# First-pair scheduling: the order of the SP queue's start-up loads and stores, and the Vector engine's share of the second chunk's layer-0 products

A Trainium2 kernel in raw Bass, reviewed for correctness before it was run.

## The reference

~~~python
import numpy as np
import jax
import jax.numpy as jnp
def _softmax(x, axis=-1):
    return jax.nn.softmax(x, axis=axis)
def _gelu(x):
    return jax.nn.gelu(x, approximate=True)
def _silu(x):
    return jax.nn.silu(x)
def _sigmoid(x):
    return jax.nn.sigmoid(x)
def _layernorm(x, axis=-1, eps=1e-05):
    m = jnp.mean(x, axis=axis, keepdims=True)
    v = jnp.var(x, axis=axis, keepdims=True)
    return (x - m) / jnp.sqrt(v + eps)
def _scatter_add(tgt, idx, src, axis=0):
    return tgt.at[idx].add(src)
def _segment_sum(src, seg, n):
    return jax.ops.segment_sum(src, seg, n)
kernel_name = 'mk_dlrm_tower_d1_rec_r8_fc60b7'
def setup_inputs(seed: int=0):
    np.random.seed(seed)
    _w = jnp.asarray
    def _rec_inputs():
        import jax
        import jax.numpy as jnp
        _tk = jax.random.key(seed)
        dense_ctx = jax.random.normal(jax.random.fold_in(_tk, 190), (512, 16), jnp.float32)
        ids = jnp.stack([jax.random.randint(jax.random.fold_in(_tk, 200 + f), (512,), 0, v, jnp.int32) for f, v in enumerate([1250, 1000, 1250, 125000, 1250, 1000, 12500, 1000, 12500, 1000, 1250, 1250, 1000, 1000, 125000, 1250, 1250, 1000, 1250, 1250, 1000, 1250, 12500, 125000, 125000, 1250, 1000, 1000, 125000, 125000, 1000, 12500, 125000, 12500, 1250, 1000, 12500, 125000, 12500])], axis=1)
        tbl_0 = 0.05 * jax.random.normal(jax.random.fold_in(_tk, 500 + 0), (1250, 16), jnp.float32)
        tbl_1 = 0.05 * jax.random.normal(jax.random.fold_in(_tk, 500 + 1), (1000, 16), jnp.float32)
        tbl_2 = 0.05 * jax.random.normal(jax.random.fold_in(_tk, 500 + 2), (1250, 16), jnp.float32)
        tbl_3 = 0.05 * jax.random.normal(jax.random.fold_in(_tk, 500 + 3), (125000, 16), jnp.float32)
        tbl_4 = 0.05 * jax.random.normal(jax.random.fold_in(_tk, 500 + 4), (1250, 16), jnp.float32)
        tbl_5 = 0.05 * jax.random.normal(jax.random.fold_in(_tk, 500 + 5), (1000, 16), jnp.float32)
        tbl_6 = 0.05 * jax.random.normal(jax.random.fold_in(_tk, 500 + 6), (12500, 16), jnp.float32)
        tbl_7 = 0.05 * jax.random.normal(jax.random.fold_in(_tk, 500 + 7), (1000, 16), jnp.float32)
        tbl_8 = 0.05 * jax.random.normal(jax.random.fold_in(_tk, 500 + 8), (12500, 16), jnp.float32)
        tbl_9 = 0.05 * jax.random.normal(jax.random.fold_in(_tk, 500 + 9), (1000, 16), jnp.float32)
        tbl_10 = 0.05 * jax.random.normal(jax.random.fold_in(_tk, 500 + 10), (1250, 16), jnp.float32)
        tbl_11 = 0.05 * jax.random.normal(jax.random.fold_in(_tk, 500 + 11), (1250, 16), jnp.float32)
        tbl_12 = 0.05 * jax.random.normal(jax.random.fold_in(_tk, 500 + 12), (1000, 16), jnp.float32)
        tbl_13 = 0.05 * jax.random.normal(jax.random.fold_in(_tk, 500 + 13), (1000, 16), jnp.float32)
        tbl_14 = 0.05 * jax.random.normal(jax.random.fold_in(_tk, 500 + 14), (125000, 16), jnp.float32)
        tbl_15 = 0.05 * jax.random.normal(jax.random.fold_in(_tk, 500 + 15), (1250, 16), jnp.float32)
        tbl_16 = 0.05 * jax.random.normal(jax.random.fold_in(_tk, 500 + 16), (1250, 16), jnp.float32)
        tbl_17 = 0.05 * jax.random.normal(jax.random.fold_in(_tk, 500 + 17), (1000, 16), jnp.float32)
        tbl_18 = 0.05 * jax.random.normal(jax.random.fold_in(_tk, 500 + 18), (1250, 16), jnp.float32)
        tbl_19 = 0.05 * jax.random.normal(jax.random.fold_in(_tk, 500 + 19), (1250, 16), jnp.float32)
        tbl_20 = 0.05 * jax.random.normal(jax.random.fold_in(_tk, 500 + 20), (1000, 16), jnp.float32)
        tbl_21 = 0.05 * jax.random.normal(jax.random.fold_in(_tk, 500 + 21), (1250, 16), jnp.float32)
        tbl_22 = 0.05 * jax.random.normal(jax.random.fold_in(_tk, 500 + 22), (12500, 16), jnp.float32)
        tbl_23 = 0.05 * jax.random.normal(jax.random.fold_in(_tk, 500 + 23), (125000, 16), jnp.float32)
        tbl_24 = 0.05 * jax.random.normal(jax.random.fold_in(_tk, 500 + 24), (125000, 16), jnp.float32)
        tbl_25 = 0.05 * jax.random.normal(jax.random.fold_in(_tk, 500 + 25), (1250, 16), jnp.float32)
        tbl_26 = 0.05 * jax.random.normal(jax.random.fold_in(_tk, 500 + 26), (1000, 16), jnp.float32)
        tbl_27 = 0.05 * jax.random.normal(jax.random.fold_in(_tk, 500 + 27), (1000, 16), jnp.float32)
        tbl_28 = 0.05 * jax.random.normal(jax.random.fold_in(_tk, 500 + 28), (125000, 16), jnp.float32)
        tbl_29 = 0.05 * jax.random.normal(jax.random.fold_in(_tk, 500 + 29), (125000, 16), jnp.float32)
        tbl_30 = 0.05 * jax.random.normal(jax.random.fold_in(_tk, 500 + 30), (1000, 16), jnp.float32)
        tbl_31 = 0.05 * jax.random.normal(jax.random.fold_in(_tk, 500 + 31), (12500, 16), jnp.float32)
        tbl_32 = 0.05 * jax.random.normal(jax.random.fold_in(_tk, 500 + 32), (125000, 16), jnp.float32)
        tbl_33 = 0.05 * jax.random.normal(jax.random.fold_in(_tk, 500 + 33), (12500, 16), jnp.float32)
        tbl_34 = 0.05 * jax.random.normal(jax.random.fold_in(_tk, 500 + 34), (1250, 16), jnp.float32)
        tbl_35 = 0.05 * jax.random.normal(jax.random.fold_in(_tk, 500 + 35), (1000, 16), jnp.float32)
        tbl_36 = 0.05 * jax.random.normal(jax.random.fold_in(_tk, 500 + 36), (12500, 16), jnp.float32)
        tbl_37 = 0.05 * jax.random.normal(jax.random.fold_in(_tk, 500 + 37), (125000, 16), jnp.float32)
        tbl_38 = 0.05 * jax.random.normal(jax.random.fold_in(_tk, 500 + 38), (12500, 16), jnp.float32)
        _rk = jax.random.fold_in(_tk, 7)
        W_top1 = 0.0606339 * jax.random.normal(jax.random.fold_in(_tk, 801), (272, 512), jnp.float32)
        W_top2 = 0.0441942 * jax.random.normal(jax.random.fold_in(_tk, 802), (512, 256), jnp.float32)
        W_top3 = 0.0625 * jax.random.normal(jax.random.fold_in(_tk, 803), (256, 1), jnp.float32)
        b_top1 = jnp.zeros((512,), jnp.float32)
        b_top2 = jnp.zeros((256,), jnp.float32)
        return (dense_ctx, ids, tbl_0, tbl_1, tbl_2, tbl_3, tbl_4, tbl_5, tbl_6, tbl_7, tbl_8, tbl_9, tbl_10, tbl_11, tbl_12, tbl_13, tbl_14, tbl_15, tbl_16, tbl_17, tbl_18, tbl_19, tbl_20, tbl_21, tbl_22, tbl_23, tbl_24, tbl_25, tbl_26, tbl_27, tbl_28, tbl_29, tbl_30, tbl_31, tbl_32, tbl_33, tbl_34, tbl_35, tbl_36, tbl_37, tbl_38, W_top1, b_top1, W_top2, b_top2, W_top3)
    dense_ctx, ids, tbl_0, tbl_1, tbl_2, tbl_3, tbl_4, tbl_5, tbl_6, tbl_7, tbl_8, tbl_9, tbl_10, tbl_11, tbl_12, tbl_13, tbl_14, tbl_15, tbl_16, tbl_17, tbl_18, tbl_19, tbl_20, tbl_21, tbl_22, tbl_23, tbl_24, tbl_25, tbl_26, tbl_27, tbl_28, tbl_29, tbl_30, tbl_31, tbl_32, tbl_33, tbl_34, tbl_35, tbl_36, tbl_37, tbl_38, W_top1, b_top1, W_top2, b_top2, W_top3 = _rec_inputs()
    def _L0_rec_setup():
        import jax, jax.numpy as jnp
        import numpy as np
        B, F, D = (1024, 39, 16)
        HIDDEN = [128, 128, 128]
        def _cin(x, Ws, bs):
            F0 = x.shape[1]
            h = x
            outs = []
            n = len(Ws)
            for i, (W, b) in enumerate(zip(Ws, bs)):
                L = W.shape[-1]
                Fk = h.shape[1]
                Wr = W.reshape(F0, Fk, L)
                z = jnp.einsum('bfd,bgd->bfgd', x, h)
                cur = jax.nn.relu(jnp.einsum('bfgd,fgl->bld', z, Wr) + b[None, :, None])
                if i != n - 1:
                    h = cur[:, :L // 2]
                    direct = cur[:, L // 2:]
                else:
                    direct = cur
                outs.append(direct)
            return jnp.concatenate(outs, axis=1).sum(-1)
        key = jax.random.key(seed)
        ks = jax.random.split(key, 8)
        x = jax.random.normal(ks[0], (B, F, D), dtype=jnp.float32)
        field_nums = [F]
        Ws, bs = ([], [])
        for i, L in enumerate(HIDDEN):
            fan_in = field_nums[0] * field_nums[-1]
            lim = np.sqrt(6.0 / fan_in)
            Ws.append(jax.random.uniform(ks[1 + i], (fan_in, L), jnp.float32, -lim, lim))
            bs.append(jnp.zeros((L,), jnp.float32))
            field_nums.append(L // 2)
        return {'x': x, 'W0': Ws[0], 'W1': Ws[1], 'W2': Ws[2], 'b0': bs[0], 'b1': bs[1], 'b2': bs[2]}
    _L0_rec_all = _L0_rec_setup()
    _L0_rec_in = {k: v for k, v in _L0_rec_all.items() if k in ('W0', 'W1', 'W2', 'b0', 'b1', 'b2')}
    del _L0_rec_all
    return {'dense_ctx': dense_ctx, 'ids': ids, 'tbl_0': tbl_0, 'tbl_1': tbl_1, 'tbl_2': tbl_2, 'tbl_3': tbl_3, 'tbl_4': tbl_4, 'tbl_5': tbl_5, 'tbl_6': tbl_6, 'tbl_7': tbl_7, 'tbl_8': tbl_8, 'tbl_9': tbl_9, 'tbl_10': tbl_10, 'tbl_11': tbl_11, 'tbl_12': tbl_12, 'tbl_13': tbl_13, 'tbl_14': tbl_14, 'tbl_15': tbl_15, 'tbl_16': tbl_16, 'tbl_17': tbl_17, 'tbl_18': tbl_18, 'tbl_19': tbl_19, 'tbl_20': tbl_20, 'tbl_21': tbl_21, 'tbl_22': tbl_22, 'tbl_23': tbl_23, 'tbl_24': tbl_24, 'tbl_25': tbl_25, 'tbl_26': tbl_26, 'tbl_27': tbl_27, 'tbl_28': tbl_28, 'tbl_29': tbl_29, 'tbl_30': tbl_30, 'tbl_31': tbl_31, 'tbl_32': tbl_32, 'tbl_33': tbl_33, 'tbl_34': tbl_34, 'tbl_35': tbl_35, 'tbl_36': tbl_36, 'tbl_37': tbl_37, 'tbl_38': tbl_38, 'W_top1': W_top1, 'b_top1': b_top1, 'W_top2': W_top2, 'b_top2': b_top2, 'W_top3': W_top3, 'L0_rec_W0': _L0_rec_in['W0'], 'L0_rec_W1': _L0_rec_in['W1'], 'L0_rec_W2': _L0_rec_in['W2'], 'L0_rec_b0': _L0_rec_in['b0'], 'L0_rec_b1': _L0_rec_in['b1'], 'L0_rec_b2': _L0_rec_in['b2']}
def reference(dense_ctx, ids, tbl_0, tbl_1, tbl_2, tbl_3, tbl_4, tbl_5, tbl_6, tbl_7, tbl_8, tbl_9, tbl_10, tbl_11, tbl_12, tbl_13, tbl_14, tbl_15, tbl_16, tbl_17, tbl_18, tbl_19, tbl_20, tbl_21, tbl_22, tbl_23, tbl_24, tbl_25, tbl_26, tbl_27, tbl_28, tbl_29, tbl_30, tbl_31, tbl_32, tbl_33, tbl_34, tbl_35, tbl_36, tbl_37, tbl_38, W_top1, b_top1, W_top2, b_top2, W_top3, L0_rec_W0, L0_rec_W1, L0_rec_W2, L0_rec_b0, L0_rec_b1, L0_rec_b2):
    import jax
    import jax.numpy as jnp
    def _L0_rec_ref(x, W0, W1, W2, b0, b1, b2):
        import jax, jax.numpy as jnp
        import numpy as np
        B, F, D = (1024, 39, 16)
        HIDDEN = [128, 128, 128]
        def _cin(x, Ws, bs):
            F0 = x.shape[1]
            h = x
            outs = []
            n = len(Ws)
            for i, (W, b) in enumerate(zip(Ws, bs)):
                L = W.shape[-1]
                Fk = h.shape[1]
                Wr = W.reshape(F0, Fk, L)
                z = jnp.einsum('bfd,bgd->bfgd', x, h)
                cur = jax.nn.relu(jnp.einsum('bfgd,fgl->bld', z, Wr) + b[None, :, None])
                if i != n - 1:
                    h = cur[:, :L // 2]
                    direct = cur[:, L // 2:]
                else:
                    direct = cur
                outs.append(direct)
            return jnp.concatenate(outs, axis=1).sum(-1)
        return _cin(x, [W0, W1, W2], [b0, b1, b2])
    e = jnp.stack([tbl_0[ids[:, 0]], tbl_1[ids[:, 1]], tbl_2[ids[:, 2]], tbl_3[ids[:, 3]], tbl_4[ids[:, 4]], tbl_5[ids[:, 5]], tbl_6[ids[:, 6]], tbl_7[ids[:, 7]], tbl_8[ids[:, 8]], tbl_9[ids[:, 9]], tbl_10[ids[:, 10]], tbl_11[ids[:, 11]], tbl_12[ids[:, 12]], tbl_13[ids[:, 13]], tbl_14[ids[:, 14]], tbl_15[ids[:, 15]], tbl_16[ids[:, 16]], tbl_17[ids[:, 17]], tbl_18[ids[:, 18]], tbl_19[ids[:, 19]], tbl_20[ids[:, 20]], tbl_21[ids[:, 21]], tbl_22[ids[:, 22]], tbl_23[ids[:, 23]], tbl_24[ids[:, 24]], tbl_25[ids[:, 25]], tbl_26[ids[:, 26]], tbl_27[ids[:, 27]], tbl_28[ids[:, 28]], tbl_29[ids[:, 29]], tbl_30[ids[:, 30]], tbl_31[ids[:, 31]], tbl_32[ids[:, 32]], tbl_33[ids[:, 33]], tbl_34[ids[:, 34]], tbl_35[ids[:, 35]], tbl_36[ids[:, 36]], tbl_37[ids[:, 37]], tbl_38[ids[:, 38]]], axis=1)
    z = _L0_rec_ref(e, L0_rec_W0, L0_rec_W1, L0_rec_W2, L0_rec_b0, L0_rec_b1, L0_rec_b2)
    z = z.reshape(z.shape[0], -1)
    h = jnp.concatenate([z, dense_ctx], axis=1)
    h = jnp.maximum(h @ W_top1 + b_top1, 0.0)
    h = jnp.maximum(h @ W_top2 + b_top2, 0.0)
    y = h @ W_top3
    return y
_drawn_inputs = setup_inputs
def setup_inputs(seed=0):
    import zlib
    import numpy as np
    out = dict(_drawn_inputs(seed))
    spreads = {'b_top1': (0.0, 2.0),
     'b_top2': (0.0, 2.0),
     'L0_rec_b0': (0.0, 0.331),
     'L0_rec_b1': (0.0, 0.487),
     'L0_rec_b2': (0.0, 0.8)}
    factors = {'tbl_0': 8.0,
     'tbl_1': 8.0,
     'tbl_2': 8.0,
     'tbl_3': 8.0,
     'tbl_4': 8.0,
     'tbl_5': 8.0,
     'tbl_6': 8.0,
     'tbl_7': 8.0,
     'tbl_8': 8.0,
     'tbl_9': 8.0,
     'tbl_10': 8.0,
     'tbl_11': 8.0,
     'tbl_12': 8.0,
     'tbl_13': 8.0,
     'tbl_14': 8.0,
     'tbl_15': 8.0,
     'tbl_16': 8.0,
     'tbl_17': 8.0,
     'tbl_18': 8.0,
     'tbl_19': 8.0,
     'tbl_20': 8.0,
     'tbl_21': 8.0,
     'tbl_22': 8.0,
     'tbl_23': 8.0,
     'tbl_24': 8.0,
     'tbl_25': 8.0,
     'tbl_26': 8.0,
     'tbl_27': 8.0,
     'tbl_28': 8.0,
     'tbl_29': 8.0,
     'tbl_30': 8.0,
     'tbl_31': 8.0,
     'tbl_32': 8.0,
     'tbl_33': 8.0,
     'tbl_34': 8.0,
     'tbl_35': 8.0,
     'tbl_36': 8.0,
     'tbl_37': 8.0,
     'tbl_38': 8.0,
     'L0_rec_W0': 8.0,
     'L0_rec_W1': 5.653,
     'L0_rec_W2': 4.807,
     'dense_ctx': 8.0}
    for name, (base, spread) in spreads.items():
        noise = np.random.default_rng([zlib.crc32(name.encode()), seed]).standard_normal(out[name].shape)
        drawn = base * np.exp(spread * noise) if base else spread * noise
        out[name] = jnp.asarray(drawn.astype(out[name].dtype))
    for name, factor in factors.items():
        out[name] = (out[name] * factor).astype(out[name].dtype)
    return out
~~~

## The kernel before

This version passed the check below.

~~~python
from contextlib import ExitStack
from itertools import cycle
import concourse.bass as bass
import concourse.mybir as mybir
F32 = mybir.dt.float32
F32R = mybir.dt.float32r
I32 = mybir.dt.int32
ALU = mybir.AluOpType
ACT = mybir.ActivationFunctionType
AX_X = mybir.AxisListType.X
P = 128
F = 39
D = 16
B = 512
CB = 32
CN = CB * D
CHUNKS = B // CB
PAIRS = CHUNKS // 2
HALF = 64
L = 128
OFFS = 20
J0 = 3
R0 = J0 * F
T0 = -(-OFFS // J0)
R0_LAST = (OFFS - J0 * (T0 - 1)) * F
T1 = -(-F // 2)
G = 4
H = 2
NG1 = -(-T1 // G)
K0 = -(-T0 // H)
XROWS = 59
NG = 10
GF = P // CB
DOUBLE = 2
C_RING = 4
HL_RING = 2
BY_POOL = {1: (1,), 2: (1, 3)}
POOLS = sum(len(g) for g in BY_POOL.values())
SPLITS = 2 * NG1 - POOLS
TOP = 512
TOP2 = 256
DENSE = 16
def build(nc, table, ids, bases, w0a, w0b, w1s, w1f, w2s, w2f, biases, denseT, wt1, bt1, wt2, bt2, wt3, out):
    ctx = ExitStack()
    with ctx:
        def sb(name, shape, dt=F32):
            return ctx.enter_context(nc.sbuf_tensor(name, shape, dt))
        def bank(name):
            return ctx.enter_context(nc.psum_tensor(name, [P, CN], F32))
        def sem(name):
            return ctx.enter_context(nc.semaphore(name))
        xT = [nc.dram_tensor(f"xT{q}", [XROWS, CN], F32, kind="Internal") for q in range(2)]
        pre_dram = nc.dram_tensor("pre_dram", [P, TOP // P * B], F32, kind="Internal")
        ids_sb = sb("ids_sb", [P, CHUNKS * NG], I32)
        bases_sb = sb("bases_sb", [P, NG], I32)
        rows_sb = sb("rows_sb", [P, 2, NG], I32)
        emb = sb("emb", [P, 2, NG, D])
        xa = sb("xa", [R0, CN])
        xb = sb("xb", [R0, T0, CN])
        xrep = sb("xrep", [P, NG1 + DOUBLE, G, CN])
        zf = sb("zf", [P, C_RING, H, CN])
        hl = sb("hl", [P, HL_RING, 2, H, CN], F32R)
        z0 = sb("z0", [R0, 2, H, CN])
        hl0 = sb("hl0", [R0, K0, 2, H, CN], F32R)
        zb = sb("zb", [P, H, CN])
        hlb = sb("hlb", [P, 2, H, CN], F32R)
        w0_sb = sb("w0_sb", [R0, 2, T0, L], F32R)
        w1_sb = sb("w1_sb", [P, 2, NG1, H, L], F32R)
        w2_sb = sb("w2_sb", [P, 2, NG1, H, L], F32R)
        w1f_sb = sb("w1f_sb", [P, NG1, H, L])
        w2f_sb = sb("w2f_sb", [P, NG1, H, L])
        bias_sb = sb("bias_sb", [P, 3])
        direct01 = sb("direct01", [P, 2, CN])
        direct2 = sb("direct2", [P, CN])
        sums01 = sb("sums01", [P, B])
        sums2 = sb("sums2", [P, B])
        wt3_sb = sb("wt3_sb", [P, TOP2 // P])
        bt1_sb = sb("bt1_sb", [P, TOP // P])
        bt2_sb = sb("bt2_sb", [P, TOP2 // P])
        zf_flat = zf[:].rearrange("p r h n -> p (r h n)")
        NW = NG1 * H * L
        w1_in_sb = zf_flat[:, 0:NW]
        w2_in_sb = zf_flat[:, NW:2 * NW]
        w0f = zf_flat[0:R0, 2 * NW:2 * NW + T0 * L]
        w0_in1 = z0[:, 1].rearrange("p h n -> p (h n)")[:, 0:T0 * L]
        w0f_tiles = w0f.rearrange("p (t l) -> p t l", l=L)
        z_first = [z0[:, 0], z0[:, 1], zb[0:R0], zf[0:R0, 0]]
        xr = [xrep[:, n].rearrange("p g n -> p (g n)") for n in range(DOUBLE)]
        wt1_sb = xr[0][:, 0:2 * TOP].rearrange("p (k m) -> p k m", m=TOP)
        wt2_sb = xr[0][:, 2 * TOP:2 * TOP + TOP // P * TOP2].rearrange("p (k m) -> p k m", m=TOP2)
        pre_sb = xr[1].rearrange("p (m b) -> p m b", b=B)
        xr1 = [xrep[:, DOUBLE + n].rearrange("p g n -> p (g n)") for n in range(DOUBLE)]
        pre_first = xr1[0].rearrange("p (m b) -> p m b", b=B)
        wt1d_sb = xr1[1][0:DENSE, 0:TOP]
        dense_sb = xr1[1][0:DENSE, TOP:TOP + B]
        top1 = zf_flat[:, 0:TOP // P * B].rearrange("p (m b) -> p m b", b=B)
        top2 = zf_flat[:, TOP // P * B:(TOP + TOP2) // P * B].rearrange("p (m b) -> p m b", b=B)
        y_sb = zf_flat[0:1, (TOP + TOP2) // P * B:((TOP + TOP2) // P + 1) * B]
        w_whole = [w0f, w1_in_sb, w2_in_sb]
        w_parts = [[w0_sb[:, s].rearrange("p t l -> p (t l)") for s in range(2)]]
        w_parts += [[w[:, s].rearrange("p g h l -> p (g h l)") for s in range(2)] for w in (w1_sb, w2_sb)]
        acc = [bank("acc0"), bank("acc1")]
        h1 = bank("h1")
        h2 = bank("h2")
        zs = ctx.enter_context(nc.psum_tensor("zs", [P, 2, H, CN], F32))
        top_banks = [h1, acc[1], zs[:, 0, 0, :], zs[:, 0, 1, :]]
        ids_in = sem("ids_in")
        small_in = sem("small_in")
        w0_in = sem("w0_in")
        w12_in = sem("w12_in")
        top_in = sem("top_in")
        dense_in = sem("dense_in")
        dense_done = sem("dense_done")
        pre_left = sem("pre_left")
        pre_stored = sem("pre_stored")
        top_sum = sem("top_sum")
        top_small_in = sem("top_small_in")
        w_step = sem("w_step")
        w_hi = sem("w_hi")
        rows_ready = sem("rows_ready")
        gathers_begun = sem("gathers_begun")
        copies_begun = sem("copies_begun")
        gathered = [sem(f"gathered{q}") for q in range(2)]
        xT_written = [sem(f"xT_written{q}") for q in range(2)]
        x0_loaded = sem("x0_loaded")
        x0_first = [sem("x0_first0"), sem("x0_first1")]
        xrep_loaded = [sem(f"xrep_loaded{g}") for g in range(NG1 + DOUBLE)]
        zf_made = sem("zf_made")
        zf_free = sem("zf_free")
        zs_made = sem("zs_made")
        hi_made = sem("hi_made")
        lo_made = sem("lo_made")
        hl_free = sem("hl_free")
        z00_made = sem("z00_made")
        z0_made = sem("z0_made")
        hi0_made = sem("hi0_made")
        lo0_made = sem("lo0_made")
        hl0_free = sem("hl0_free")
        zb_made = sem("zb_made")
        hib_made = sem("hib_made")
        lob_made = sem("lob_made")
        hlb_free = sem("hlb_free")
        h1_ready = sem("h1_ready")
        h2_ready = sem("h2_ready")
        direct01_ready = sem("direct01_ready")
        direct2_ready = sem("direct2_ready")
        sums01_done = sem("sums01_done")
        sums2_done = sem("sums2_done")
        top_done = sem("top_done")
        top_relu = sem("top_relu")
        y_done = sem("y_done")
        y_out = sem("y_out")
        block = ctx.enter_context(nc.Block())
        def group(layer, c, g):
            return c * (2 * NG1) + ((layer - 1) * NG1 + g)
        def pools_before(layer, g):
            return (len(BY_POOL[1]) if layer == 2 else 0) + sum(1 for b in BY_POOL[layer] if b < g)
        def split_group(layer, c, g):
            return c * SPLITS + ((layer - 1) * NG1 + g - pools_before(layer, g))
        def pool_group(layer, c, g):
            return c * POOLS + pools_before(layer, g)
        def over_pairs(eng, pair):
            pair(0, True, False)
            with eng.Fori(1, PAIRS - 1) as i:
                pair(i, False, False)
            pair(PAIRS - 1, False, True)
        def split_half(g):
            return 1 if g == NG1 - 1 else 0
        def xrep_loads(g):
            return 3 if g == NG1 - 1 else 2
        def known(c, *values):
            return isinstance(c, int) and c in values
        def xrep_slot(q, g):
            return q * DOUBLE + g if g < DOUBLE else g + DOUBLE
        def tiles0(k):
            return min(H, T0 - H * k)
        def product0(eng, k, dst):
            n = tiles0(k)
            made = z0_made if k else z00_made
            eng.tensor_tensor(dst[:, 0:n, :], xb[:, H * k:H * k + n, :],
                              xa[:].unsqueeze(1).to_broadcast([R0, n, CN]), ALU.mult).then_inc(made, 1)
        def rest0(eng, c, k):
            n = tiles0(k)
            eng.wait_ge(hi0_made, (c - 1) * K0 + (k + 1))
            eng.tensor_tensor(hl0[:, k, 1, 0:n, :], z0[:, k % 2, 0:n, :], hl0[:, k, 0, 0:n, :].bitcast(F32),
                              ALU.subtract).then_inc(lo0_made, 1)
        @block.sync
        def _(sp):
            sp.dma_start(ids_sb[:], ids).then_inc(ids_in, 16)
            sp.dma_start(bases_sb[:], bases).then_inc(ids_in, 16)
            sp.dma_start(bias_sb[:], biases).then_inc(small_in, 16)
            sp.dma_start(w0f, w0a.rearrange("p t l -> p (t l)")).then_inc(w0_in, 16)
            sp.dma_start(w0_in1, w0b.rearrange("p t l -> p (t l)")).then_inc(w0_in, 16)
            sp.dma_start(wt1d_sb, wt1[2 * P:, :]).then_inc(dense_in, 16)
            sp.dma_start(dense_sb, denseT).then_inc(dense_in, 16)
            sp.dma_start(w1_in_sb, w1s).then_inc(w12_in, 16)
            sp.dma_start(w2_in_sb, w2s).then_inc(w12_in, 16)
            sp.dma_start(w1f_sb[:].rearrange("p g h l -> p (g h l)"), w1f).then_inc(w12_in, 16)
            sp.dma_start(w2f_sb[:].rearrange("p g h l -> p (g h l)"), w2f).then_inc(w12_in, 16)
            sp.dma_start(wt3_sb[:], wt3).then_inc(top_small_in, 16)
            sp.dma_start(bt1_sb[:], bt1).then_inc(top_small_in, 16)
            sp.dma_start(bt2_sb[:], bt2).then_inc(top_small_in, 16)
            def transpose_x(i, q, meanwhile=None):
                sp.wait_ge(gathered[q], (i + 1) * (NG * 16))
                sp.sem_inc(copies_begun, 1)
                if not known(i, 0):
                    sp.wait_ge(x0_loaded, (i * 2 + q - 1) * (2 * J0 * 16))
                    sp.sem_inc(copies_begun, 1)
                    for g in range(NG1):
                        sp.wait_ge(xrep_loaded[xrep_slot(q, g)],
                                   (i if g < DOUBLE else i * 2 + q - 1) * (xrep_loads(g) * 16))
                        sp.sem_inc(copies_begun, 1)
                for row0, n0, n1, parts in ((0, 0, NG - 1, P), (0, NG - 1, NG, (F - GF * (NG - 1)) * CB),
                                            (F, 0, (XROWS - F) // GF, P)):
                    dst = bass.AP(tensor=xT[q], offset=(row0 + GF * n0) * CN,
                                  ap=[[D, parts], [GF * CN, n1 - n0], [1, D]])
                    sp.dma_start(dst, emb[0:parts, q, n0:n1, :]).then_inc(xT_written[q], 16)
                if meanwhile is not None:
                    meanwhile()
                sp.wait_ge(xT_written[q], (i + 1) * (3 * 16))
                sp.sem_inc(copies_begun, 1)
            def load_first_x0():
                rows = [slice(j * F, (j + 1) * F) for j in range(J0)]
                for j in range(J0):
                    sp.dma_start(xa[rows[j], :], xT[0].ap()[0:F, :]).then_inc(x0_first[0], 16)
                for t0, t1, loaded in ((0, H, x0_first[0]), (H, 2 * H, x0_first[1]), (2 * H, T0, x0_loaded)):
                    for j in range(J0):
                        window = bass.AP(tensor=xT[0], offset=(J0 * t0 + j) * CN,
                                         ap=[[CN, F], [J0 * CN, t1 - t0], [1, CN]])
                        sp.dma_start(xb[rows[j], t0:t1, :], window).then_inc(loaded, 16)
                sp.sem_inc(x0_loaded, J0 * 16)
            def load_x0(i, q):
                c = i * 2 + q
                if not known(c, 0):
                    sp.wait_ge(z00_made, c)
                    sp.sem_inc(copies_begun, 1)
                    sp.wait_ge(z0_made, c * (K0 - 1))
                for j in range(J0):
                    rows = slice(j * F, (j + 1) * F)
                    sp.dma_start(xa[rows, :], xT[q].ap()[0:F, :]).then_inc(x0_loaded, 16)
                    window = bass.AP(tensor=xT[q], offset=j * CN, ap=[[CN, F], [J0 * CN, T0], [1, CN]])
                    sp.dma_start(xb[rows, :, :], window).then_inc(x0_loaded, 16)
            def load_xrep(i, q, groups):
                c = i * 2 + q
                for g in groups:
                    back = 2 if g < DOUBLE else 1
                    if not (isinstance(c, int) and c < back):
                        if g in BY_POOL[2]:
                            sp.wait_ge(zb_made, pool_group(2, c - back, g) + 1)
                        elif g == NG1 - 1:
                            sp.wait_ge(zf_made, group(2, c - back, g) + 1)
                        else:
                            sp.wait_ge(zs_made, split_group(2, c - back, g) + 1)
                    slot = xrep_slot(q, g)
                    for a in range(2):
                        n = G - 1 if g == NG1 - 1 and a else G
                        src = bass.AP(tensor=xT[q], offset=(2 * G * g + a) * CN,
                                      ap=[[0, HALF], [2 * CN, n], [1, CN]])
                        sp.dma_start(xrep[a * HALF:(a + 1) * HALF, slot, 0:n, :], src).then_inc(xrep_loaded[slot], 16)
                    if g == NG1 - 1:
                        src = bass.AP(tensor=xT[q], offset=(F - 1) * CN, ap=[[0, HALF], [1, CN]])
                        sp.dma_start(xrep[HALF:P, slot, G - 1, :], src).then_inc(xrep_loaded[slot], 16)
            early, late = range(DOUBLE), range(DOUBLE, NG1)
            transpose_x(0, 0)
            load_first_x0()
            load_xrep(0, 0, range(0, 1))
            transpose_x(0, 1, lambda: load_xrep(0, 0, range(1, 2)))
            load_x0(0, 1)
            load_xrep(0, 0, range(2, NG1))
            sp.wait_ge(pre_left, TOP // P)
            sp.dma_start(pre_dram.ap(), xr1[0]).then_inc(pre_stored, 16)
            sp.wait_ge(pre_stored, 16)
            sp.sem_inc(copies_begun, 1)
            def pair(i, first, last):
                for q in range(2):
                    if last and q == 1:
                        break
                    i1, q1 = (i, 1) if q == 0 else (i + 1, 0)
                    load_xrep(i1, q1, early)
                    if not last:
                        transpose_x(i + 1, q)
                        load_x0(i + 1, q)
                    load_xrep(i1, q1, late)
            over_pairs(sp, pair)
            sp.wait_ge(zb_made, pool_group(2, CHUNKS - 2, 1) + 1)
            sp.wait_ge(zs_made, split_group(2, CHUNKS - 2, 0) + 1)
            sp.dma_start(xr[1], pre_dram.ap()).then_inc(top_in, 16)
            sp.dma_start(wt1_sb[0:HALF, 0, :], wt1[HALF:P, :]).then_inc(top_in, 16)
            sp.dma_start(wt1_sb[HALF:P, 0, :], wt1[0:HALF, :]).then_inc(top_in, 16)
            sp.dma_start(wt1_sb[:, 1, :], wt1[P:2 * P, :]).then_inc(top_in, 16)
            sp.dma_start(wt2_sb, wt2.rearrange("(k p) n -> p k n", p=P)).then_inc(top_in, 16)
            sp.wait_ge(y_done, 1)
            sp.dma_start(out.rearrange("b o -> o b"), y_sb).then_inc(y_out, 16)
            sp.wait_ge(y_out, 16)
        @block.gpsimd
        def _(pool):
            def begin_gather(i, q):
                if not known(i, 0):
                    pool.wait_ge(xT_written[q], i * (3 * 16))
                pool.tensor_tensor(rows_sb[:, q, :], ids_sb[:, bass.ds((i * 2 + q) * NG, NG)],
                                   bases_sb[:], ALU.add).then_inc(rows_ready, 1)
                pool.wait_ge(rows_ready, i * 2 + (q + 1))
                pool.sem_inc(gathers_begun, 1)
            def gather(q, gathers):
                for g in gathers:
                    n = min(P, (F - GF * g) * CB)
                    pool.indirect_dma_start(
                        out=emb[0:n, q, g, :], out_offset=None, in_=table,
                        in_offset=bass.IndirectOffsetOnAxis(ap=rows_sb[0:n, q, g:g + 1], axis=0),
                    ).then_inc(gathered[q], 16)
            def product(c, k):
                if k < 2:
                    pool.wait_ge(x0_loaded, (c + 1) * (2 * J0 * 16))
                if not (known(c, 1) and k < 2):
                    pool.wait_ge(lo0_made, (c - 1) * K0 + (k - 1))
                product0(pool, k, z0[:, k % 2])
            def rest_b(layer, c, g):
                pool.wait_ge(hib_made, pool_group(layer, c, g) + 1)
                pool.tensor_tensor(hlb[:, 1], zb[:], hlb[:, 0].bitcast(F32), ALU.subtract).then_inc(lob_made, 1)
            pool.wait_ge(ids_in, 32)
            for c in range(3):
                begin_gather(c // 2, c % 2)
                gather(c % 2, range(NG))
            pool.wait_ge(hl0_free, K0)
            def pair(i, first, last):
                for q in range(2):
                    c = i * 2 + q
                    start = first and q == 0
                    gathers = not known(c, *range(CHUNKS - 3, CHUNKS))
                    if start:
                        product(1, 0)
                        product(1, 1)
                        rest_b(1, 0, 1)
                        rest0(pool, 1, 0)
                        product(1, 2)
                        begin_gather(1, 1)
                        gather(1, range(NG))
                        rest_b(2, 0, 1)
                        product(2, 0)
                        product(2, 1)
                        rest0(pool, 2, 0)
                        rest_b(2, 0, 3)
                        product(2, 2)
                        rest0(pool, 2, 1)
                        rest_b(1, 1, 1)
                        product(2, 3)
                        rest0(pool, 2, 2)
                        rest0(pool, 2, 3)
                        continue
                    if gathers:
                        begin_gather(i + 1 + q, 1 - q)
                        gather(1 - q, range(0, 3))
                    if not known(c, 1):
                        rest_b(1, c, 1)
                    if gathers:
                        gather(1 - q, range(3, NG))
                    if not last:
                        product(c + 2, 1)
                        rest0(pool, c + 2, 0)
                    rest_b(2, c, 1)
                    if not last:
                        product(c + 2, 2)
                        rest0(pool, c + 2, 1)
                    rest_b(2, c, 3)
                    if not last:
                        product(c + 2, 3)
                        rest0(pool, c + 2, 2)
                        rest0(pool, c + 2, 3)
            pair(0, True, False)
            with pool.Fori(1, PAIRS - 2) as i:
                pair(i, False, False)
            pair(PAIRS - 2, False, False)
            pair(PAIRS - 1, False, True)
        @block.vector
        def _(dve):
            h_of = {1: h1, 2: h2}
            def products(dst, layer, c, q, g, half, made):
                in0 = xrep[:, xrep_slot(q, g), half * H:(half + 1) * H, :]
                dve.tensor_tensor(dst, in0, h_of[layer][:].unsqueeze(1).to_broadcast([P, H, CN]),
                                  ALU.mult).then_inc(made, 1)
            def float_products(layer, c, q, g):
                dve.wait_ge(zf_free, group(layer, c, g) + 1)
                products(zf[:, next(zf_slots)], layer, c, q, g, 1 - split_half(g), zf_made)
            def split_products(layer, c, q, g):
                if g in BY_POOL[layer]:
                    at = pool_group(layer, c, g)
                    if not known(at, 0):
                        dve.wait_ge(lob_made, at)
                    products(zb[:], layer, c, q, g, split_half(g), zb_made)
                    return
                at = split_group(layer, c, g)
                if not known(at, 0, 1):
                    dve.wait_ge(lo_made, at - 1)
                products(zs[:, made[0] % 2], layer, c, q, g, split_half(g), zs_made)
                made[0] += 1
            def group_rest(layer, c, g, back):
                n = made[0] - 1 - back
                dve.wait_ge(hi_made, split_group(layer, c, g) + 1)
                dve.tensor_tensor(hl[:, n % HL_RING, 1], zs[:, n % 2], hl[:, n % HL_RING, 0].bitcast(F32),
                                  ALU.subtract).then_inc(lo_made, 1)
            def stage(layer, c, q, loaded=None):
                waiting = None
                for g in range(NG1):
                    if loaded is not None:
                        dve.wait_ge(*loaded(g))
                    if layer == 2 and g == NG1 - 1:
                        split_products(layer, c, q, g)
                        float_products(layer, c, q, g)
                    else:
                        float_products(layer, c, q, g)
                        split_products(layer, c, q, g)
                    if waiting is not None:
                        group_rest(layer, c, waiting, 0 if g in BY_POOL[layer] else 1)
                        waiting = None
                    if g not in BY_POOL[layer]:
                        waiting = g
                group_rest(layer, c, waiting, 0)
            def sum_over_d(sums, direct, c, done):
                dve.tensor_reduce(sums[:, bass.ds(c * CB, CB)],
                                  direct.rearrange("p (b d) -> p b d", d=D), AX_X,
                                  ALU.add).then_inc(done, 1)
            def layer2_sums(c):
                dve.wait_ge(direct2_ready, c + 1)
                sum_over_d(sums2, direct2[:], c, sums2_done)
            def layer01_sums(c, q):
                dve.wait_ge(direct01_ready, (c + 1) * 2)
                sum_over_d(sums01, direct01[:, q], c, sums01_done)
            dve.wait_ge(w0_in, 32)
            dve.tensor_tensor(w0f, w0f, w0_in1, ALU.add).then_inc(w_step, 1)
            dve.wait_ge(w_hi, 3)
            for w, src in zip(w_parts, w_whole):
                dve.tensor_tensor(w[1], src, w[0].bitcast(F32), ALU.subtract).then_inc(w_step, 1)
            dve.wait_ge(w_step, 4)
            for w in (w1_sb, w2_sb):
                dve.tensor_copy(w[HALF:P, 0, NG1 - 1, H - 1, :],
                                w[HALF:P, 1, NG1 - 1, H - 1, :].bitcast(F32)).then_inc(w_step, 1)
            for k in range(K0):
                dve.wait_ge(*((x0_first[0], 2 * J0 * 16), (x0_first[1], J0 * 16), (x0_loaded, 2 * J0 * 16))[min(k, 2)])
                product0(dve, k, z_first[k])
            dve.wait_ge(pre_left, TOP // P)
            zf_slots = cycle(range(C_RING))
            made = [0]
            def pair(i, first, last):
                for q in range(2):
                    c = i * 2 + q
                    dve.wait_ge(h1_ready, (c + 1) * 2)
                    stage(1, c, q, lambda g: (xrep_loaded[xrep_slot(q, g)],
                                              (i + 1 if g < DOUBLE else c + 1) * (xrep_loads(g) * 16)))
                    if not (first and q == 0):
                        layer2_sums(c - 1)
                        layer01_sums(c - 1, 1 - q)
                        if not last:
                            dve.wait_ge(lo0_made, c * K0 + 3)
                            dve.wait_ge(x0_loaded, (c + 3) * (2 * J0 * 16))
                            product0(dve, 0, z0[:, 0])
                    else:
                        dve.wait_ge(lo0_made, 1)
                        rest0(dve, 1, 1)
                        rest0(dve, 1, 2)
                        dve.wait_ge(lo0_made, 2)
                        product0(dve, 3, z0[:, 1])
                        rest0(dve, 1, 3)
                    dve.wait_ge(h2_ready, (c + 1) * 2)
                    stage(2, c, q)
            over_pairs(dve, pair)
            layer01_sums(CHUNKS - 1, 1)
            layer2_sums(CHUNKS - 1)
            dve.wait_ge(top_in, 5 * 16)
            for m in range(TOP // P):
                dve.wait_ge(top_done, m + 1)
                dve.tensor_tensor(pre_sb[:, m, :], top_banks[m][:], pre_sb[:, m, :], ALU.add).then_inc(top_sum, 1)
        @block.tensor
        def _(pe):
            pe.sem_inc(zf_free, C_RING)
            pe.sem_inc(hl_free, HL_RING)
            banks = cycle(acc)
            zf_slots = cycle(range(C_RING))
            used = [0]
            def first_layer0():
                bank = next(banks)
                for k in range(K0):
                    pe.wait_ge(*((z0_made, k) if k else (z00_made, 1)))
                    for u in range(tiles0(k)):
                        t = H * k + u
                        rows = R0_LAST if t == T0 - 1 else R0
                        mm = pe.matmul(bank[:], w0f_tiles[0:rows, t, :], z_first[k][0:rows, u, :],
                                       start=(t == 0), stop=(t == T0 - 1))
                    mm.then_inc(hl0_free, 1)
            def layer0(c, bank_read):
                bank = next(banks)
                pe.wait_ge(*bank_read)
                for k in range(K0):
                    n = tiles0(k)
                    pe.wait_ge(hi0_made, (c - 1) * K0 + (k + 1))
                    for part_w, part_z in ((1, 0), (0, 0), (0, 1)):
                        if part_z:
                            pe.wait_ge(lo0_made, (c - 1) * K0 + (k + 1))
                        for u in range(n):
                            t = H * k + u
                            rows = R0_LAST if t == T0 - 1 else R0
                            mm = pe.matmul(bank[:], w0_sb[0:rows, part_w, t, :], hl0[0:rows, k, part_z, u, :],
                                           start=(t == 0 and part_w == 1),
                                           stop=(t == T0 - 1 and part_z == 1))
                    mm.then_inc(hl0_free, 1)
            def layer12(layer, c, bank_read):
                w, wf = ((w1_sb, w1f_sb), (w2_sb, w2f_sb))[layer - 1]
                bank = next(banks)
                pe.wait_ge(*bank_read)
                def split_pass(g, parts, part_w, part_z, stop=False):
                    for u in range(H):
                        rows = P
                        if g == NG1 - 1 and u == H - 1:
                            if part_w:
                                continue
                            rows = HALF if part_z else P
                        mm = pe.matmul(bank[:], w[0:rows, part_w, g, u, :], parts[0:rows, part_z, u, :],
                                       start=False, stop=(stop and u == H - 1))
                    return mm
                def rest_pass(g, back, stop=False):
                    pe.wait_ge(lo_made, split_group(layer, c, g) + 1)
                    split_pass(g, hl[:, (used[0] - 1 - back) % HL_RING], 0, 1, stop).then_inc(hl_free, 1)
                def pool_passes(g, stop=False):
                    pe.wait_ge(lob_made, pool_group(layer, c, g) + 1)
                    split_pass(g, hlb, 1, 0)
                    split_pass(g, hlb, 0, 0)
                    split_pass(g, hlb, 0, 1, stop).then_inc(hlb_free, 1)
                waiting = None
                for g in range(NG1):
                    if g == (NG1 - 1 if layer == 1 else 3):
                        pool_passes(1)
                    pe.wait_ge(zf_made, group(layer, c, g) + 1)
                    slot = next(zf_slots)
                    for u in range(H):
                        mm = pe.matmul(bank[:], wf[:, g, u, :], zf[:, slot, u, :],
                                       start=(g == 0 and u == 0), stop=False)
                    mm.then_inc(zf_free, 1)
                    if g not in BY_POOL[layer]:
                        pe.wait_ge(hi_made, split_group(layer, c, g) + 1)
                        parts = hl[:, used[0] % HL_RING]
                        used[0] += 1
                        split_pass(g, parts, 1, 0)
                        split_pass(g, parts, 0, 0)
                    if waiting is not None:
                        rest_pass(waiting, 0 if g in BY_POOL[layer] else 1)
                        waiting = None
                    if g not in BY_POOL[layer]:
                        waiting = g
                rest_pass(waiting, 0, stop=(layer == 1))
                if layer == 2:
                    pool_passes(3, stop=True)
            def top1_pass(m, k, c0, c1):
                return pe.matmul(top_banks[m][:, c0:c1], wt1_sb[:, k, m * P:(m + 1) * P],
                                 (sums01, sums2)[k][:, c0:c1], start=(k == 0), stop=(k == 1))
            pe.wait_ge(dense_in, 32)
            pe.wait_ge(w_hi, 1)
            for m in range(TOP // P):
                pe.matmul(zs[:, m // 2, m % 2, :], wt1d_sb[:, m * P:(m + 1) * P], dense_sb, start=True,
                          stop=True).then_inc(dense_done, 1)
            pe.wait_ge(w_step, 6)
            first_layer0()
            def pair(i, first, last):
                for q in range(2):
                    c = i * 2 + q
                    end = last and q == 1
                    layer12(1, c, (w12_in, 64) if first and q == 0 else (direct01_ready, c * 2 + 1))
                    if not end:
                        layer0(c + 1, (direct01_ready, 1) if first and q == 0 else (direct2_ready, c))
                    else:
                        pe.wait_ge(top_in, 5 * 16)
                        pe.wait_ge(sums01_done, CHUNKS - 1)
                        pe.wait_ge(sums2_done, CHUNKS - 1)
                        next(banks)
                        for m in range(2):
                            for k in range(2):
                                top1_pass(m, k, 0, B - CB)
                    layer12(2, c, (direct01_ready, c * 2 + 2))
            over_pairs(pe, pair)
            pe.wait_ge(sums01_done, CHUNKS)
            for m in range(TOP // P):
                top1_pass(m, 0, B - CB if m < 2 else 0, B)
            pe.wait_ge(sums2_done, CHUNKS)
            for m in range(TOP // P):
                top1_pass(m, 1, B - CB if m < 2 else 0, B).then_inc(top_done, 1)
            pe.wait_ge(top_small_in, 3 * 16)
            for k in range(TOP // P):
                pe.wait_ge(top_relu, k + 1)
                for m in range(TOP2 // P):
                    mm = pe.matmul(zs[:, 1, m, :], wt2_sb[:, k, m * P:(m + 1) * P], top1[:, k, :],
                                   start=(k == 0), stop=(k == TOP // P - 1))
                    if k == TOP // P - 1:
                        mm.then_inc(top_done, 1)
            for k in range(TOP2 // P):
                pe.wait_ge(top_relu, TOP // P + k + 1)
                mm = pe.matmul(acc[0][0:1, :], wt3_sb[:, k:k + 1], top2[:, k, :],
                               start=(k == 0), stop=(k == TOP2 // P - 1))
            mm.then_inc(top_done, 1)
        @block.scalar
        def _(act):
            lo, hi = slice(0, HALF), slice(HALF, P)
            banks = cycle(acc)
            made = [0]
            def relu(dst, src, rows, layer):
                return act.activation(dst, src, ACT.Relu, bias=bias_sb[rows, layer:layer + 1])
            def split0(c, k):
                n = tiles0(k)
                act.wait_ge(hl0_free, (c - 1) * K0 + (k + 1))
                if k == 0:
                    act.wait_ge(z00_made, c + 1)
                else:
                    act.wait_ge(z0_made, c * (K0 - 1) + k)
                act.copy(hl0[:, k, 0, 0:n, :], z0[:, k % 2, 0:n, :]).then_inc(hi0_made, 1)
            def split12(layer, c, g):
                if g in BY_POOL[layer]:
                    at = pool_group(layer, c, g)
                    if not known(at, 0):
                        act.wait_ge(hlb_free, at)
                    act.wait_ge(zb_made, at + 1)
                    act.copy(hlb[:, 0], zb[:]).then_inc(hib_made, 1)
                    return
                at = split_group(layer, c, g)
                act.wait_ge(hl_free, at + 1)
                act.wait_ge(zs_made, at + 1)
                act.copy(hl[:, made[0] % HL_RING, 0], zs[:, made[0] % 2]).then_inc(hi_made, 1)
                made[0] += 1
            def layer0(c, q):
                bank = next(banks)
                act.wait_ge(hl0_free, (c + 1) * K0)
                if not known(c, 0):
                    act.wait_ge(zs_made, split_group(1, c - 1, NG1))
                relu(h1[lo, :], bank[lo, :], lo, 0).then_inc(h1_ready, 1)
                relu(h1[hi, :], bank[lo, :], lo, 0).then_inc(h1_ready, 1)
                if not known(c, 0, 1):
                    act.wait_ge(sums01_done, c - 1)
                relu(direct01[hi, q, :], bank[hi, :], hi, 0).then_inc(direct01_ready, 1)
            def layer1(c, q):
                bank = next(banks)
                act.wait_ge(hl_free, split_group(1, c, NG1) + HL_RING)
                if not known(c, 0):
                    act.wait_ge(zf_made, group(2, c - 1, NG1))
                relu(h2[lo, :], bank[lo, :], lo, 1).then_inc(h2_ready, 1)
                relu(h2[hi, :], bank[lo, :], lo, 1).then_inc(h2_ready, 1)
                relu(direct01[lo, q, :], bank[hi, :], hi, 1).then_inc(direct01_ready, 1)
            def layer2(c, bank):
                act.wait_ge(hlb_free, pool_group(2, c, NG1))
                if not known(c, 0):
                    act.wait_ge(sums2_done, c)
                relu(direct2[:], bank[:], slice(0, P), 2).then_inc(direct2_ready, 1)
            act.wait_ge(small_in, 16)
            act.wait_ge(w12_in, 64)
            act.wait_ge(w_step, 1)
            for w, src in zip(w_parts, w_whole):
                act.copy(w[0], src).then_inc(w_hi, 1)
            for m in range(TOP // P):
                act.wait_ge(dense_done, m + 1)
                act.copy(pre_first[:, m, :], zs[:, m // 2, m % 2, :]).then_inc(pre_left, 1)
            layer0(0, 0)
            layer2_bank = [None]
            def pair(i, first, last):
                for q in range(2):
                    c = i * 2 + q
                    start = first and q == 0
                    for g in range(NG1):
                        split12(1, c, g)
                        if start and g >= 2:
                            split0(1, g - 2)
                        if known(c, 1):
                            if g in (0, 2):
                                split0(2, 2 + g // 2)
                        elif g == 0 and not start and not (last and q == 1):
                            split0(c + 1, 3)
                        if g == 2 and not start:
                            layer2(c - 1, layer2_bank[0])
                    if start:
                        split0(1, 3)
                    layer1(c, q)
                    if not last and not start:
                        split0(c + 2, 0)
                    if last and q == 1:
                        next(banks)
                    for g in range(NG1):
                        split12(2, c, g)
                        if g == 2 and not (last and q == 1):
                            layer0(c + 1, 1 - q)
                        if g in (1, 4) and not last and not start:
                            split0(c + 2, 1 + g // 4)
                        if g >= 3 and start:
                            split0(2, g - 3)
                    layer2_bank[0] = next(banks)
            over_pairs(act, pair)
            layer2(CHUNKS - 1, layer2_bank[0])
            act.wait_ge(top_small_in, 3 * 16)
            for m in range(TOP // P):
                act.wait_ge(top_sum, m + 1)
                act.activation(top1[:, m, :], pre_sb[:, m, :], ACT.Relu,
                               bias=bt1_sb[:, m:m + 1]).then_inc(top_relu, 1)
            for m in range(TOP2 // P):
                act.wait_ge(top_done, TOP // P + m + 1)
                act.activation(top2[:, m, :], zs[:, 1, m, :], ACT.Relu,
                               bias=bt2_sb[:, m:m + 1]).then_inc(top_relu, 1)
            act.wait_ge(top_done, TOP // P + TOP2 // P + 1)
            act.copy(y_sb, acc[0][0:1, :]).then_inc(y_done, 1)
def kernel(**inputs):
    import numpy as np
    import concourse.bacc as bacc
    from concourse.bass_utils import run_bass_kernel_spmd
    a = {n: np.asarray(v) for n, v in inputs.items()}
    tables = [a[f"tbl_{f}"] for f in range(F)]
    first_row = np.cumsum([0] + [t.shape[0] for t in tables[:-1]])
    ids = np.zeros((B, NG * GF), np.int32)
    ids[:, :F] = a["ids"]
    ids = ids.reshape(CHUNKS, CB, NG, GF).transpose(3, 1, 0, 2).reshape(P, CHUNKS * NG)
    bases = np.zeros(NG * GF, np.int32)
    bases[:F] = first_row
    bases = np.repeat(bases.reshape(NG, GF).T, CB, axis=0)
    w0 = a["L0_rec_W0"].reshape(F, F, L)
    w0a = np.zeros((J0, F, T0, L), w0.dtype)
    w0b = np.zeros((J0, F, T0, L), w0.dtype)
    f = np.arange(F)
    for k in range(OFFS):
        t, j = divmod(k, J0)
        w0a[j, :, t] = w0[f, (f + k) % F]
        if k:
            w0b[j, :, t] = w0[(f + k) % F, f]
    w12 = []
    for name in ("L0_rec_W1", "L0_rec_W2"):
        w = np.concatenate([a[name], a[name][-HALF:]]).reshape(NG1, 2, H, P, L)
        w[-1] = w[-1, ::-1].copy()
        w = w.transpose(1, 3, 0, 2, 4).reshape(2, P, NG1 * H * L)
        w12.append((w[0], w[1]))
    arrays = {
        "table": np.concatenate(tables, axis=0),
        "ids": ids,
        "bases": bases,
        "w0a": w0a.reshape(R0, T0, L),
        "w0b": w0b.reshape(R0, T0, L),
        "w1s": w12[0][0],
        "w1f": w12[0][1],
        "w2s": w12[1][0],
        "w2f": w12[1][1],
        "biases": np.stack([a["L0_rec_b0"], a["L0_rec_b1"], a["L0_rec_b2"]], axis=1),
        "denseT": a["dense_ctx"].T,
        "wt1": a["W_top1"],
        "bt1": a["b_top1"].reshape(TOP // P, P).T,
        "wt2": a["W_top2"],
        "bt2": a["b_top2"].reshape(TOP2 // P, P).T,
        "wt3": a["W_top3"].reshape(TOP2 // P, P).T,
    }
    arrays = {n: np.ascontiguousarray(v) for n, v in arrays.items()}
    nc = bacc.Bacc("TRN2", target_bir_lowering=False, num_devices=1)
    args = {n: nc.dram_tensor(n, v.shape, mybir.dt.from_np(v.dtype), kind="ExternalInput").ap()
            for n, v in arrays.items()}
    y = nc.dram_tensor("y", (B, 1), F32, kind="ExternalOutput").ap()
    build(nc, out=y, **args)
    r = run_bass_kernel_spmd(nc, [arrays], core_ids=[0])
    return r.results[0]["y"]
~~~

## The change

The change shortens the start-up of the pipeline. On the SP queue, the store of `pre_dram` no longer blocks the queue. The second `xT[0]` transpose is issued first, and the wait for that store, with the chunk-1 `xrep` loads it protects, runs while the transpose is in flight. On the Vector engine, the last layer-0 product of chunk 1 moves ahead of one split remainder, so that `xa` and `xb` are released to the next load sooner.

~~~diff
--- before.py
+++ after.py
@@ -268,18 +268,24 @@
             load_x0(0, 1)
             load_xrep(0, 0, range(2, NG1))
             sp.wait_ge(pre_left, TOP // P)
             sp.dma_start(pre_dram.ap(), xr1[0]).then_inc(pre_stored, 16)
-            sp.wait_ge(pre_stored, 16)
-            sp.sem_inc(copies_begun, 1)
             def pair(i, first, last):
                 for q in range(2):
                     if last and q == 1:
                         break
                     i1, q1 = (i, 1) if q == 0 else (i + 1, 0)
-                    load_xrep(i1, q1, early)
+                    if first and q == 0:
+                        def rest():
+                            sp.wait_ge(pre_stored, 16)
+                            sp.sem_inc(copies_begun, 1)
+                            load_xrep(0, 1, early)
+                        transpose_x(1, 0, rest)
+                    else:
+                        load_xrep(i1, q1, early)
+                        if not last:
+                            transpose_x(i + 1, q)
                     if not last:
-                        transpose_x(i + 1, q)
                         load_x0(i + 1, q)
                     load_xrep(i1, q1, late)
             over_pairs(sp, pair)
             sp.wait_ge(zb_made, pool_group(2, CHUNKS - 2, 1) + 1)
@@ -455,11 +461,12 @@
                             product0(dve, 0, z0[:, 0])
                     else:
                         dve.wait_ge(lo0_made, 1)
                         rest0(dve, 1, 1)
-                        rest0(dve, 1, 2)
+                        dve.wait_ge(hi0_made, 3)
                         dve.wait_ge(lo0_made, 2)
                         product0(dve, 3, z0[:, 1])
+                        rest0(dve, 1, 2)
                         rest0(dve, 1, 3)
                     dve.wait_ge(h2_ready, (c + 1) * 2)
                     stage(2, c, q)
             over_pairs(dve, pair)
~~~

## The check

The check is the build for the chip, then a run in the instruction-level simulator with its race detector on. The run must end, and the outputs must be finite and agree with the reference within bounds. The ways it can end:

A. it passes
B. a data race: two accesses to the same memory (SBUF, PSUM or DRAM) that nothing orders, a PSUM bank conflict among them
C. a semaphore race: a wait that different increments can meet, or an increment or clear that is not ordered with a wait and can change what the wait sees
D. deadlock or hang: instructions wait on each other for ever, whether the build finds the cycle, the simulator stops, or the run times out
E. NaN or inf turns up in an output or on the way
F. wrong values: finite, but they differ from the reference by more than the check allows
G. a read of memory that was never written or still holds another tile's data, or an access out of bounds
H. the build refuses the kernel: no space, an operand or instruction that the hardware rules do not allow, or a check of the builder such as low-precision accumulation
I. the chip stops the program with an error

## The review, before the run

**Vector reorder, the place that deserves the least trust.** `K0` is 4.

`z0_made` is raised by two engines here. Chunk 0 leaves it at 3. GpSimd's `product(1, 1)` and `product(1, 2)` take it to 4 and 5, and the Vector `product0(dve, 3, z0[:, 1])` takes it to 6.

If the Vector product overtook `product(1, 2)`, ACT's `split0(1, 2)`, which waits for 3+2 = 5, would pass on the wrong increment. It would then read an unfinished `z0[:, 0]`. Previously `rest0(dve, 1, 2)` prevented this through its own wait on `hi0_made` 3.

The new `dve.wait_ge(hi0_made, 3)` keeps that edge. Only ACT raises `hi0_made`, and its third increment is `split0(1, 2)`, which has already waited for `z0_made` 5. The order of the increments is still fixed.

Reuse of `z0[:, 1]` by the product:
- ACT's read in `split0(1, 1)` is covered by `hi0_made` 3.
- The Vector engine's own read in `rest0(dve, 1, 1)` is covered by `dve.wait_ge(lo0_made, 2)`. Increment 1 is GpSimd's `rest0(pool, 1, 0)`, which the Vector engine waited for first, so 2 can only be its own.
- PE's earlier `z_first[1]` reads are covered by GpSimd's `hl0_free` wait, carried through `product(1, 1)`.

`lo0_made` still counts k = 0, 1, 2, 3 in order.
- `product(2, 0)` waits for 3, which is `rest0(1, 2)`, the last reader of `z0[:, 0]`.
- `product(2, 1)` waits for 4, which is `rest0(1, 3)`. It precedes GpSimd's `rest0(pool, 2, 0)`, so the fifth increment cannot come early.
- PE's layer-0 waits of k+1 still name the right halves of `hl0`.

`rest0(1, 3)` waits for `hi0_made` 4. That needs ACT's `split0(1, 3)` at `z0_made` 6, which the product supplies earlier in Vector order. The loop has no cycle.

`load_x0(1, 0)` waits for `z00_made` 2 and `z0_made` 6. Since 6 is still the last product of chunk 1, no reader of `xa` or `xb` remains.

**SP reorder.** `load_xrep(0, 1, early)` writes slots 2 and 3, which start as `xr1[0]` (`pre_first`) and `xr1[1]` (`wt1d_sb`, `dense_sb`).
- Slot 2 is still read by the `pre_dram` store. `rest()` waits for `pre_stored` 16 before loading.
- Slot 3 was read by PE. The SP wait for `pre_left` 4 follows ACT's waits on `dense_done`, so those matmuls have finished.
- The loads read `xT[1]`. Its `xT_written[1]` 48 was awaited at the end of `transpose_x(0, 1, ...)`.

The hoisted copies write `xT[0]` from `emb[:, 0]`. Their guards in `transpose_x` are unchanged:
- `gathered[0]` at 320.
- `x0_loaded` at 96. Chunk 1's `load_x0` is issued only after the chunk-0 products, so 96 means chunk 0.
- `xrep_loaded` at 32 for slots 0, 1, 4 and 5, and 48 for slot 6.

None of these concerns slots 2 or 3, so the later early load is not awaited before it is issued.

**Deadlock.** The early load now sits behind `gathered[0]` 320. GpSimd issues that gather in its opening `for c in range(3)`, before `pool.wait_ge(hl0_free, K0)`. It needs only `xT_written[0]` 48, already produced. Nothing there needs chunk 1's `xrep`.

**Other trips.** The special case is `first and q == 0` only. Loop trips, `q == 1` and the last pair run the same calls in the same order as before. `copies_begun` is never waited on. The final read of `pre_dram` still follows the SP wait for `pre_stored`.

Shapes, dtypes, PSUM banks, accumulation flags and arithmetic are untouched. Same-engine dependences on the Vector engine keep explicit semaphores, which the Trainium skill's "VectorE: DVE Perf Modes" page names among the cures for a stale read after a write.

Chances: A 93%, B 2.5%, C 2%, D 1%, E 0.3%, F 0.5%, G 0.3%, H 0.3%, I 0.1%.

Forecast: A

## The result

The version passed the check.

## Which parts matter

Each of these was run through the same check:

- the change without its part at lines 272 to 273 (from `sp.wait_ge(pre_stored, 16)`) of the kernel before: passed the check
- the change without its part at lines 279 to 281 (from `load_xrep(i1, q1, early)`) of the kernel before: failed with a data race ("RaceCondition: Single-core race (core 0) / WRITE(xrep) without proper synchronization with prior op READ(xrep) that updates pre_stored to 16, but this WRITE only waited on pre_stored >= 0. Both are SDMA packets (numbered per (queue, engine) ring, over the whole run, in the order their producers registered them): prior is packets on HWDGE queue of SP (qSPDynamicHW) engines 0,1,2,3,4,5,6,7,8,9,10,11,12,13,14,15 (#49 on engine 0); current is packets on HWDGE queue of SP (qSPDynamicHW) engines 0,1,2,3,4,5,6,7,8,9,10,11,12,13,14,15 (#50 on engine 0): the two ")
- the change without its part at lines 459 to 462 (from `rest0(dve, 1, 2)`) of the kernel before: passed the check

## Why

The version passed. The change has two halves, and one of the runs with a part left out tests the SP half without the Vector half.

**The store of `pre_dram` and the early loads.** The store reads `xr1[0]`, which is `xrep` slot 2. `load_xrep(0, 1, early)` overwrites that slot. The change deletes the blocking wait after the store and puts `sp.wait_ge(pre_stored, 16)` into `rest()`, directly before the loads. The semaphore belongs to one DMA, so 16 means that all of that store has completed.

The runs show that a wait on `pre_stored` is needed before these loads:
- With the old wait gone and the old pair code kept, no wait on `pre_stored` remains before the loads. That run failed: "WRITE(xrep) without proper synchronization with prior op READ(xrep) that updates pre_stored to 16, but this WRITE only waited on pre_stored >= 0". Both DMAs sit on SP's queue, so issue order alone was not accepted.
- With the old wait kept as well as the new one, the check passed. The second wait is then merely redundant.

Slot 3 (`wt1d_sb`, `dense_sb`) needs no new wait. `sp.wait_ge(pre_left, TOP // P)` stays. ACT's four increments of `pre_left` follow its waits on `dense_done`, so the matmuls that read the slot are finished.

**The hoisted transpose.** `transpose_x(1, 0, rest)` keeps its own guards: `gathered[0]` at 2 · 160 = 320, `x0_loaded` at 96, and `xrep_loaded` at 32 or 48 for chunk 0's slots. All come from work issued earlier. The third gather is issued in `for c in range(3)` and needs `xT_written[0]` at 48 from SP, which the first transpose already awaited. The Vector engine's `stage(1, 1, 1, ...)` and `transpose_x(1, 1)` do wait on the chunk-1 loads that now come later, but none of the guards above depends on those loads, so no cycle arises. Had the transpose needed slots 2 or 3 to be loaded first, SP would have waited for its own later instruction (not run).

**The Vector reorder.** `z0_made` has two producers. Chunk 0 leaves it at 3. GpSimd's `product(1, 1)` and `product(1, 2)` make 4 and 5, and the Vector `product0(dve, 3, z0[:, 1])` makes 6. ACT's `split0(1, 2)` waits for 5.

Formerly the `hi0_made` wait inside `rest0(dve, 1, 2)` held the Vector product behind that split. Moving `rest0` later would have dropped the edge. `dve.wait_ge(hi0_made, 3)` restores it, because ACT gives the third `hi0_made` only after it has seen `z0_made` at 5.

Without that line, nothing would order GpSimd's `product(1, 2)` with the Vector product. `lo0_made` at 2 is the Vector engine's own increment, and `product(1, 2)` waits only for 1. ACT could meet 5 on the wrong increment, and would then read `z0[:, 0]` before or during its write. `load_x0(1, 0)` waits for 6, which takes all three chunk-1 increments in whatever order they come, since `product(2, 1)` cannot start before that load.

The moved `rest0(dve, 1, 2)` reads `z0[:, 0]`, while the product writes `z0[:, 1]`. `lo0_made` still counts k = 0, 1, 2, 3, so `product(2, 0)` at 3 and `product(2, 1)` at 4 still follow the last readers.

**Not settled.** The run without the Vector part restores the old order and passed. It shows only that the SP half does not depend on the Vector half. No run kept the new order without `dve.wait_ge(hi0_made, 3)`, so its necessity rests on the counting above. No timing is shown, so whether start-up became shorter is unknown.

## On a chip

The pass shows that the simulated schedule is ordered and its values are within bounds; nothing shown says whether the new start-up order is faster on a chip. The wait for all 16 of `pre_stored` should carry over, since the Trainium skill's "DMA: Bandwidth & Descriptors" page says the full increment means the data has landed and that sharing a queue does not order two DMAs. Nothing shown tells whether the missing wait in the failed run would damage values on hardware.

## The review in hindsight

The forecast was right. Two steps decided it. The first was the line that `rest()` "waits for `pre_stored` 16 before loading", which names slot 2 and the DMA still reading it. The run without the pair part failed on exactly that access.

The second was counting `z0_made` over its two producers and finding that `dve.wait_ge(hi0_made, 3)` "keeps that edge". That count holds when redone from the code, though no run tests that line alone.

The review called the Vector reorder the place that deserves least trust. The runs neither support nor refute that ranking. The only demonstrated failure nearby is on the SP side, where the review stated the wait but did not say what its absence would cause.

## What to carry to other kernels

When a wait is moved later so that other work can start first, list every access it used to protect and check that the wait still stands before each of them, on whichever engine or queue it runs. Here its loss was reported as a race even between two DMAs of one queue. When an instruction that contains a wait is moved down, look for what else that wait ordered, above all increments of a semaphore with two producers. Count which engine makes each value, and restore the edge explicitly if the moved instruction was the one that fixed the order.
